# A change to a kernel

A Trainium2 kernel in raw Bass. Each change is traced through the code before it is run; then its result is given, and at the end why.

## The inputs

From the reference program:

~~~python
kernel_name = 'mk_sandwich_d1_jaxref_r4_17c95f'
~~~

The reference program's inputs, by name, type and shape:

~~~text
L0_attn_hidden_states: float32 [2, 2048, 256]
L0_attn_Wq: float32 [256, 256]
L0_attn_bq: float32 [256]
L0_attn_Wk: float32 [256, 256]
L0_attn_bk: float32 [256]
L0_attn_Wv: float32 [256, 256]
L0_attn_bv: float32 [256]
L0_attn_Wo: float32 [768, 256]
L0_attn_bo: float32 [256]
L0_attn_Wg: float32 [256, 3]
L0_attn_bg: float32 [3]
L0_attn_Wc: float32 [1024, 256]
L0_attn_bc: float32 [256]
L0_attn_Ws: float32 [256, 1]
L0_attn_bs: float32 [1]
L0_ffn_wqkv: float32 [2, 256, 1536]
L0_ffn_q_scale: float32 [2, 64]
L0_ffn_k_scale: float32 [2, 64]
L0_ffn_wo: float32 [2, 512, 256]
L0_ffn_ln_g: float32 [2, 256]
L0_ffn_ln_b: float32 [2, 256]
L0_ffn_w1: float32 [2, 256, 1364]
L0_ffn_b1: float32 [2, 1364]
L0_ffn_w2: float32 [2, 682, 256]
L0_ffn_b2: float32 [2, 256]
~~~

## The kernel

This version passes the check below. Parts that the changes do not touch are left out, as marked.

~~~python
from contextlib import ExitStack
import numpy as np
import concourse.bass as bass
from concourse import mybir
ALU = mybir.AluOpType
ACT = mybir.ActivationFunctionType
F32 = mybir.dt.float32
F32R = mybir.dt.float32r
AX_X = mybir.AxisListType.X
P = 128
B, N, D = 2, 2048, 256
DC = D // P
NB = B * N // P
BPB = N // P
GB = 4
NG = NB // GB
GPB = NG // B
GT = GB * P
RATIO, SEL, WIN = 4, 128, 64
NCOMP = N // RATIO
SCALE = 0.25
WK = WIN + WIN // 2
UT = 4 * WIN + WIN // 2
SPREAD = 112
LATE = 2
ROUNDS = SEL // 8
SEGS = 4
NCOM = B * (NCOMP // P)
MADE = 23
BO_GROUPS = (1, 2, 3, 5, 6, 7)
DEPTH, HEADS, DH = 2, 8, 64
INNER = HEADS * DH
QK_SCALE = 8.0
HID = 682
FC = 6
# ... lines 36 to 41 left out
MARK = -3.4e38
# ... lines 43 to 46 left out
def hs_slot(t):
    return t + t // BPB
def build(nc, x0, Wq, bq, Wk, bk, Wv, bv, Wo, bo, Wg, bg, Wc, bc, Ws, bs,
          wqkv, q_scale, k_scale, wo, ln_g, ln_b, w1, b1, w2, b2, rope_base, out):
    with ExitStack() as ctx:
        base = [(nc.sbuf_base + 63) // 64 * 64]
        def place(name, shape, dt=F32):
            size = 4 * int(np.prod(shape[1:]))
            at = base[0]
            base[0] += (size + 31) // 32 * 32
            assert base[0] <= nc.sbuf_top, (name, base[0])
            return nc.alloc_sbuf_tensor_at(name, shape, dt, offset=at)
# ... lines 59 to 64 stand in the diff
        mask_tab = place("mask_tab", [P, 2, P])
        mask_odd = place("mask_odd", [P, 2, P])
        mask_even = place("mask_even", [P, 2, P])
        neg_half = place("neg_half", [P, 16])
        warm = place("warm", [P, 1])
# ... lines 70 to 72 left out
        stage0_base = base[0]
        rope_at = base[0]
        rope = place("rope", [P, BPB, 2, 2, DH])
        wqkv_at = base[0]
# ... lines 77 to 110 left out
        base[0] = rope_at
# ... lines 112 to 115 left out
        base[0] = work_base
# ... lines 117 to 120 left out
        base[0] = wqkv_at
# ... lines 122 to 128 left out
        base[0] = stage0_base
        xnT = place("xnT", [P, DC, B * N])
# ... lines 131 to 133 left out
        wc_sb = place("wc_sb", [P, RATIO * DC, D])
# ... lines 135 to 137 left out
        bqkc_sb = place("bqkc_sb", [P, 3, DC])
        bo_bc = place("bo_bc", [P, D])
        iota1 = place("iota1", [P, P])
        gate = place("gate", [P, NB, 3])
        gsum = place("gsum", [P, NB])
        mask_win = place("mask_win", [P, WK])
        wp_sb = place("wp_sb", [P, 3, DC, D])
        bp_bc = place("bp_bc", [P, 3, D])
        bv_col = place("bv_col", [P, DC])
        after_const = base[0]
        base[0] = max(after_const, work_base)
# ... lines 149 to 165 left out
        base[0] = after_const
# ... lines 167 to 171 left out
        tokT = place("tokT", [P, DC, NCOMP])
        qTc = place("qTc", [P, DC, NCOMP])
        kTc = place("kTc", [P, DC, NCOMP])
        vc = place("vc", [P, NCOMP // P, D])
        pc = place("pc", [P, 2, NCOMP])
        pTc = place("pTc", [P, 2, NCOMP // P, P])
        c_max = place("c_max", [P, NCOM + B, 4])
        co = place("co", [P, NCOM, D])
        tokS = place("tokS", [P, B, DC, P])
        qS = place("qS", [P, B, DC, P])
        kS = place("kS", [P, B, DC, P])
        vS = place("vS", [P, B, D])
        sc_col = place("sc_col", [P, NB])
        sc_row = place("sc_row", [NB, P])
# ... lines 186 to 191 stand in the diff
        count = place("count", [NB, 2, P])
        before_me = place("before_me", [NB, 4])
        rank = place("rank", [NB, 3, P])
# ... lines 195 to 200 stand in the diff
        consts_ready = sem("consts_ready")
        phase_done = sem("phase_done")
        waited = sem("waited")
        HIDDEN = (0, 1, 2, 3, 6, 7, 4, 5)
        EXPED = (0, 1, 2, 3, 6, 4, 7, 5)
# ... lines 206 to 222 left out
        def settle(eng):
            eng.sem_inc(waited, 1)
# ... lines 225 to 234 left out
        w_qk = sem("w_qk")
# ... lines 236 to 247 left out
        x1_made = sem("x1_made")
        x1_stats = sem("x1_stats")
        x1_aggr = sem("x1_aggr")
        x1_step = sem("x1_step")
        x1_root = sem("x1_root")
# ... lines 253 to 258 stand in the diff
        row_made = sem("row_made")
        seg_moved = sem("seg_moved")
        counted = sem("counted")
        ranked = sem("ranked")
        x1_stored = sem("x1_stored")
        hs_moved = sem("hs_moved")
        gate_step = sem("gate_step")
        gate_exp = sem("gate_exp")
# ... lines 267 to 280 left out
        topk_step = sem("topk_step")
        tok_ps = sem("tok_ps")
        tok_ready = sem("tok_ready")
        com_qk_ps = sem("com_qk_ps")
        com_qk = sem("com_qk")
        com_v_ps = sem("com_v_ps")
        com_v = sem("com_v")
        com_s = sem("com_s")
        com_m = sem("com_m")
        com_nm = sem("com_nm")
        com_e = sem("com_e")
        com_f = sem("com_f")
        com_pt_ps = sem("com_pt_ps")
# ... lines 294 to 301 stand in the diff
        bo_added = sem("bo_added")
        raw_attn = sem("raw_attn")
        raw_ffn = sem("raw_ffn")
        split_hi = sem("split_hi")
        wo_loaded = sem("wo_loaded")
        ffn_loaded = sem("ffn_loaded")
        ffn_split = sem("ffn_split")
        sc_made = sem("sc_made")
# ... lines 310 to 384 left out
        def _(sp):
# ... lines 386 to 410 left out
            sp.dma_start(wc_sb[:], Wc.rearrange("(c p) n -> p c n", p=P)).then_inc(w_loaded, 16)
            for g in range(4, NG):
                load_x(g)
            sp.dma_start(wq_sb[:], Wq.rearrange("(c p) n -> p c n", p=P)).then_inc(w_qk, 16)
            sp.dma_start(wk_sb[:], Wk.rearrange("(c p) n -> p c n", p=P)).then_inc(w_qk, 16)
            for i, v in enumerate((bq, bk, bc)):
                sp.dma_start(bqkc_sb[:, i], col(v)).then_inc(w_qk, 16)
            sp.dma_start(bo_bc[:], row_bc(bo)).then_inc(w_qk, 16)
            for started in (v_ready, win_add, x_attn, x_ffn, nT_ps, nT_lo, *out_stored):
                sp.sem_inc(started, 1)
            sp.wait_ge(row_made, 1)
# ... lines 422 to 428 stand in the diff
            end_phase(sp, 1)
            arrive(sp)
            sp.dma_start(wo_sb[:], wo[0].rearrange("(c p) n -> p c n", p=P)).then_inc(wo_loaded, 16)
            for g in range(4):
                sp.dma_start(x0_in[:, g], group_of(x0_b, g)).then_inc(x0_loaded[g], 16)
# ... lines 434 to 438 left out
            def move_group(g):
                sp.wait_ge(x_made, GB * (g + 1))
                shift_down(hs_attn, g * GB + g // GPB, x_sb[:, g * GB:(g + 1) * GB, P:D], GB, hs_moved)
# ... lines 442 to 512 left out
        def _(pool):
# ... lines 514 to 526 left out
            for g in range(NG):
                some = slice(g * GB, (g + 1) * GB)
# ... lines 529 to 538 left out
            pool.affine_select(out=order_tab[:, 0], in_=order_tab[:, 0], compare_op=ALU.is_gt, fill=0.0, base=0,
                               pattern=[[1, NB]], channel_multiplier=-1).then_inc(sc_made, 1)
            pool.affine_select(out=order_tab[:, 1, 0:BPB], in_=order_tab[:, 1, 0:BPB], compare_op=ALU.is_gt, fill=0.0, base=BPB,
                               pattern=[[0, BPB]], channel_multiplier=-1).then_inc(sc_made, 1)
            pool.affine_select(out=order_tab[:, 1, BPB:NB], in_=order_tab[:, 1, BPB:NB], compare_op=ALU.is_ge, fill=0.0, base=-BPB,
                               pattern=[[0, BPB]], channel_multiplier=1).then_inc(sc_made, 1)
            pool.affine_select(out=mask_tab[:, 1], in_=mask_tab[:, 1], compare_op=ALU.is_ge, fill=BIG, base=0,
                               pattern=[[1, P]], channel_multiplier=-1).then_inc(sc_made, 1)
            pool.affine_select(out=mask_even[:, 0], in_=mask_even[:, 0], compare_op=ALU.is_ge, fill=BIG, base=0,
                               pattern=[[-1, P]], channel_multiplier=1).then_inc(sc_made, 1)
            pool.affine_select(out=mask_win[0:WIN], in_=mask_win[0:WIN], compare_op=ALU.is_gt, fill=-BIG, base=WIN,
                               pattern=[[-1, WK]], channel_multiplier=0).then_inc(sc_made, 1)
            pool.wait_ge(sc_made, 16)
            pool.affine_select(out=order_tab[:, 0, BPB:NB], in_=order_tab[:, 0, BPB:NB], compare_op=ALU.is_ge, fill=0.0, base=-BPB,
                               pattern=[[0, BPB]], channel_multiplier=1).then_inc(sc_made, 1)
            pool.affine_select(out=mask_win[WIN:P], in_=mask_win[WIN:P], compare_op=ALU.is_ge, fill=-BIG, base=-WIN // 2,
                               pattern=[[1, WK]], channel_multiplier=0).then_inc(sc_made, 1)
            pool.wait_ge(sc_made, 18)
# ... lines 557 to 566 stand in the diff
            settle(pool)
            for g in BO_GROUPS:
                some = slice(g * GB, (g + 1) * GB)
                pool.tensor_tensor(x_sb[:, some, :], x_sb[:, some, :], bo_bc[:, None, :].broadcast_to([P, GB, D]), ALU.add).then_inc(bo_added, 1)
            await_phase(pool, 1)
            def sum_scales(g):
# ... lines 573 to 577 left out
                pool.tensor_scalar(m_t[:, 0], var, 1.0 + 1e-5, 4e-11, ALU.mult, ALU.add).then_inc(m_step, 1)
# ... lines 579 to 581 left out
                pool.tensor_tensor(m_t[:, 1], m_mv[:, i, :, 0], m_scale[:, i], ALU.mult).then_inc(m_step, 1)
# ... lines 583 to 737 left out
        @block.scalar
        def _(act):
            act.wait_ge(consts_ready, 1)
            act.activation(warm[:], warm[:], ACT.Exp).then_inc(gate_exp, 1)
            def turned_out(g):
# ... lines 743 to 748 stand in the diff
            def qk_out(b):
                for i, (dst, first) in enumerate(((qTc, 4), (kTc, 2 * (1 - b)))):
                    for m in range(DC):
                        act.wait_ge(com_qk_ps, 4 * b + 2 * i + m + 1)
                        act.activation(dst[:, m], bank[:, first + m], ACT.Identity, bias=bqkc_sb[:, i, m:m + 1]).then_inc(com_qk, 1)
            def com_exp(n):
# ... lines 755 to 757 left out
                act.activation(pc[:, n % 2, 0:t_of(n)], bank[:, 4 + n % 2, 0:t_of(n)], ACT.Exp, bias=c_max[:, n, 1:2], scale=SCALE,
                               accum_out=c_max[:, n, 2:3]).then_inc(com_e, 1)
            def com_turned(n):
# ... lines 761 to 763 left out
                act.activation(pTc[:, n % 2, 0:t_of(n) // P], bank[:, 2 + n % 2, 0:t_of(n)].rearrange("p (k q) -> p k q", q=P),
                               ACT.Copy).then_inc(com_pt, 1)
# ... lines 766 to 768 left out
            act.activation(bv_rep[:], bv_col[:, :, None].broadcast_to([P, DC, P]), ACT.Copy).then_inc(wp_ready, 1)
            act.wait_ge(wp_ps, 1)
            act.activation(wvT[:], bank[:, 6].rearrange("p (c m) -> p c m", c=DC), ACT.Copy).then_inc(wp_ready, 1)
            turned_out(2)
            for i in range(3):
                act.wait_ge(wp_ps, 2 + i)
                act.activation(wp_sb[:, i], bank[:, 4 + i].rearrange("p (c n) -> p c n", c=DC), ACT.Copy).then_inc(wp_ready, 1)
            act.wait_ge(wp_ps, 5)
            act.activation(bp_bc[:, 0:2], bank[:, 2].rearrange("p (c n) -> p c n", c=2), ACT.Copy).then_inc(wp_ready, 1)
            act.activation(bp_bc[:, 2], bank[:, 3, 0:D], ACT.Copy).then_inc(wp_ready, 1)
# ... lines 779 to 789 stand in the diff
            com_exp(2)
            com_turned(1)
            com_exp(3)
            tok_out(1, 0)
            com_turned(2)
# ... lines 795 to 815 stand in the diff
                com_turned(NCOM + b)
            end_phase(act, 1)
            def unit_out(k):
                h, u = divmod(k, 4)
# ... lines 820 to 823 left out
                if u < DC:
                    act.activation(qTw[:, h % 2, m, :, 0, :], bank[:, k % 2, 0:4 * WIN].rearrange("p (j t) -> p j t", t=WIN),
                                   ACT.Identity, bias=bqkc_sb[:, 0, m:m + 1])
                    act.activation(qTw[:, h % 2, m, :, 1, :], bank[:, k % 2, WIN // 2:UT].rearrange("p (j t) -> p j t", t=WIN),
                                   ACT.Identity, bias=bqkc_sb[:, 0, m:m + 1]).then_inc(win_qk, 1)
                else:
                    act.activation(kTw[:, h % 2, m], bank[:, k % 2, 0:UT], ACT.Identity, bias=bqkc_sb[:, 1, m:m + 1]).then_inc(win_qk, 1)
# ... lines 831 to 839 left out
            def norm_sum(b):
# ... lines 841 to 844 left out
                act.activation(xs_st[:, r], x_sb[:, b, :], ACT.Identity, bias=m_shift[:, g % 2, r:r + 1],
                               scale=m_scale[:, g % 2, r:r + 1]).then_inc(m_norm, 1)
            def norm_x1(b):
                g, r = divmod(b, GB)
                act.wait_ge(x1_root, g + 1)
                act.activation(x_sb[:, b, :], x0_in[:, g % 4, r], ACT.Identity, bias=f_shift[:, g % 2, r:r + 1],
                               scale=f_r[:, g % 2, r:r + 1]).then_inc(x_made, 1)
# ... lines 852 to 874 left out
            for lay in range(DEPTH):
# ... lines 876 to 1051 left out
                def norm_hi(n, half):
                    for c in range(DC):
                        act.wait_ge(nT_ps, 1 + n + 1)
                        act.activation(h_hi[:, half, c], bank[:, 6 + c], ACT.Identity, bias=ln_gb[:, 1, c:c + 1],
                                       scale=ln_gb[:, 0, c:c + 1]).then_inc(nT_hi, 1)
                def norm_apply(n, g):
# ... lines 1058 to 1060 left out
                    for b in range(GB):
                        t = g * GB + b
                        for c, src in enumerate((x_sb[:, t, 0:P], hs_ffn[:, t + t // BPB, :])):
                            act.activation(hn[:, b, c * P:(c + 1) * P], src, ACT.Identity, bias=n_shift[:, b:b + 1],
                                           scale=rstd[:, b:b + 1]).then_inc(n_norm, 1)
                def last_norm(g, i, load):
# ... lines 1067 to 1070 left out
                    for b in range(GB):
                        act.activation(f_y[:, i, b], x_sb[:, g * GB + b, :], ACT.Identity, bias=l_shift[:, i, b:b + 1],
                                       scale=f_rstd[:, i, b:b + 1]).then_inc(f_norm, 1)
# ... lines 1074 to 1076 left out
                def group(u, i, first, before):
                    g = u * 2 + i
                    k = lay * NG + g
                    for j in range(FC):
# ... lines 1081 to 1095 left out
                        if i == 0 and j == 5 and lay + 1 < DEPTH:
                            act.wait_ge(raw_attn, 16 * (lay + 2))
                            act.activation(wqkv_hi[:, :, bass.ds(u * SHARE, SHARE)], raw[:, 0:2, bass.ds(u * SHARE, SHARE)],
                                           ACT.Copy).then_inc(split_hi, 1)
# ... lines 1100 to 1105 left out
                if not last:
                    act.activation(warm[:], warm[:], ACT.Exp).then_inc(gate_exp, 1)
                    end_phase(act, 4 + 2 * lay)
                else:
                    last_norm(NG - 1, 1, NG // 2)
        @block.tensor
        def _(pe):
            pe.wait_ge(consts_ready, 1)
            def turn(g):
# ... lines 1115 to 1121 stand in the diff
            def marks(g):
                pe.wait_ge(xnT_ready, 2 * (g + 1))
                for t in range(g * GB, (g + 1) * GB):
                    for c in range(DC):
                        mm = pe.matmul(bank[:, 7, 4 * t:4 * t + 4], xnT[:, c, t * P:(t + 1) * P], wsg_sb[:, c], start=(c == 0), stop=(c == DC - 1))
                mm.then_inc(sg_ps, 1)
# ... lines 1128 to 1135 stand in the diff
            def com_qk_of(b, i):
                w_sb, first = ((wq_sb, 4), (wk_sb, 2 * (1 - b)))[i]
                for m in range(DC):
                    for c in range(DC):
                        mm = pe.matmul(bank[:, first + m], w_sb[:, c, m * P:(m + 1) * P], tokT[:, c], start=(c == 0), stop=(c == DC - 1))
                    mm.then_inc(com_qk_ps, 1)
            def com_values(b):
                for kb in range(NCOMP // P):
                    for c in range(DC):
                        mm = pe.matmul(bank[:, 6 + kb // 2, (kb % 2) * D:(kb % 2 + 1) * D], tokT[:, c, kb * P:(kb + 1) * P], wp_sb[:, 0, c],
                                       start=(c == 0), stop=(c == DC - 1))
                mm.then_inc(com_v_ps, 1)
# ... lines 1148 to 1155 stand in the diff
                    pe.wait_ge(com_qk, 4 * (b + 1))
                    qT_of, kT_of = [qTc[:, c, qb * P:(qb + 1) * P] for c in range(DC)], [kTc[:, c] for c in range(DC)]
                if n >= 2:
                    pe.wait_ge(com_e, n - 1)
                for c in range(DC):
                    mm = pe.matmul(bank[:, 4 + n % 2, 0:t_of(n)], qT_of[c], kT_of[c], start=(c == 0), stop=(c == DC - 1))
                mm.then_inc(com_s, 1)
            def com_turn(n):
                pe.wait_ge(com_e, n + 1)
                if n >= 2:
                    pe.wait_ge(com_pt, n - 1)
                for kb in range(t_of(n) // P):
                    tr = pe.transpose(bank[:, 2 + n % 2, kb * P:(kb + 1) * P], pc[:, n % 2, kb * P:(kb + 1) * P], ident[:])
                tr.then_inc(com_pt_ps, 1)
            def com_out(n):
                pe.wait_ge(com_pt, n + 1)
                pe.wait_ge(com_v, n // (NCOMP // P) + 1 if n < NCOM else B + n - NCOM + 1)
                if n >= 2:
                    pe.wait_ge(com_add, n - 1)
                last = t_of(n) // P - 1
                for kb in range(last + 1):
                    v_of = vc[:, kb] if n < NCOM else vS[:, n - NCOM]
                    mm = pe.matmul(bank[:, 6 + n % 2, 0:D], pTc[:, n % 2, kb], v_of, start=(kb == 0), stop=(kb == last))
                mm.then_inc(com_o, 1)
            def select(b):
                pe.wait_ge(sel_made, b + 1)
                for m in range(DC):
                    for c in range(BPB):
                        mm = pe.matmul(bank[:, b, m * P:(m + 1) * P], x_sb[:, b * BPB + c, m * P:(m + 1) * P], sel_m[:, b, c],
                                       start=(c == 0), stop=(c == BPB - 1))
# ... lines 1186 to 1201 stand in the diff
            pe.wait_ge(w_small, 16 * 4)
            marks(0)
            pe.wait_ge(w_prep, 16 * 3)
            for c in range(DC):
                for m in range(DC):
                    tr = pe.transpose(bank[:, 6, (c * DC + m) * P:(c * DC + m + 1) * P], wv_sb[:, m, c * P:(c + 1) * P], ident[:])
            tr.then_inc(wp_ps, 1)
            turn(2)
            marks(1)
            pe.wait_ge(wp_ready, 2)
            for i in range(3):
                for m in range(DC):
                    for c in range(DC):
                        mm = pe.matmul(bank[:, 4 + i, m * D:(m + 1) * D], wvT[:, c, m * P:(m + 1) * P], wo3_sb[:, i * DC + c],
                                       start=(c == 0), stop=(c == DC - 1))
                mm.then_inc(wp_ps, 1)
            for i in range(3):
                for c in range(DC):
                    mm = pe.matmul(bank[:, 2 + i // 2, (i % 2) * D:(i % 2 + 1) * D], bv_rep[:, c], wo3_sb[:, i * DC + c],
                                   start=(c == 0), stop=(c == DC - 1))
            mm.then_inc(wp_ps, 1)
# ... lines 1223 to 1259 stand in the diff
            com_out(2)
            com_turn(3)
            com_out(3)
            pe.wait_ge(tok_ready, 4)
            pe.wait_ge(com_e, 4)
            com_qk_of(1, 0)
            com_qk_of(1, 1)
# ... lines 1267 to 1295 stand in the diff
                com_out(NCOM + b)
            end_phase(pe, 1)
            def token(j):
                return j // BPB * N + j % BPB * WIN
            def unit(k):
                h, u = divmod(k, 4)
                m = u % DC
                w_sb = (wq_sb, wk_sb)[u // DC]
                if k >= 2:
                    pe.wait_ge(win_qk, k - 1)
                for c in range(DC):
                    mm = pe.matmul(bank[:, k % 2, 0:UT], w_sb[:, c, m * P:(m + 1) * P], xnT[:, c, token(4 * h):token(4 * h) + UT],
                                   start=(c == 0), stop=(c == DC - 1))
                mm.then_inc(win_qk_ps, 1)
            def win_values(j):
                if j >= 2:
                    pe.wait_ge(win_v, j - 1)
                for c in range(DC):
                    mm = pe.matmul(bank[0:WK, 2 + j % 2, 0:D], xnT[:, c, token(j):token(j) + WK], wp_sb[:, 2, c], start=(c == 0), stop=(c == DC - 1))
                mm.then_inc(win_v_ps, 1)
            def win_scores(j):
# ... lines 1317 to 1320 left out
                for m in range(DC):
                    mm = pe.matmul(bank[:, 5, 0:WK], qTw[:, i, m, s].rearrange("p a b -> p (a b)"), kTw[:, i, m, s * WIN:s * WIN + WK],
# ... lines 1323 to 1349 left out
            for lay in range(DEPTH):
# ... lines 1351 to 1378 left out
                def project(b, to, done):
# ... lines 1380 to 1409 left out
                    for c in range(DC):
                        pe.matmul(bank[:, to], hT_hi[:, c], wqkv_hi[:, c, cols], start=(c == 0), stop=False)
                        pe.matmul(bank[:, to], hT_hi[:, c], wqkv_lo[:, c, cols], start=False, stop=False)
                        mm = pe.matmul(bank[:, to], hT_lo[:, c], wqkv_hi[:, c, cols], start=False, stop=(c == DC - 1))
# ... lines 1414 to 1434 left out
                def scores(b, part):
# ... lines 1436 to 1475 left out
                    for j in (2 * part, 2 * part + 1):
                        for e in range(2):
                            rows64 = slice(e * DH, (e + 1) * DH)
                            mm = pe.matmul(bank[:, 3 + e, (j % 2) * 2 * P:(j % 2 + 1) * 2 * P], qT[rows64, j],
# ... lines 1480 to 1530 left out
                def values(b, j):
# ... lines 1532 to 1555 left out
                    for c in range(2):
                        for e in range(2):
                            h = 2 * j + e
                            mm = pe.matmul(bank[e * DH:(e + 1) * DH, 7, j * P:(j + 1) * P], v_sb[:, c, h * DH:(h + 1) * DH],
# ... lines 1560 to 1605 left out
                def up(k, j, half, fresh):
# ... lines 1607 to 1613 left out
                    for i, (to, first, n) in enumerate(groups):
# ... lines 1615 to 1617 left out
                        for c in range(DC):
                            pe.matmul(to, w1_hi[:, c, cols], h_hi[:, half, c], start=(c == 0), stop=False)
                            pe.matmul(to, w1_lo[:, c, cols], h_hi[:, half, c], start=False, stop=False)
                            mm = pe.matmul(to, w1_hi[:, c, cols], h_lo[:, half, c], start=False, stop=(c == DC - 1))
                        mm.then_inc((g_ps, a_ps)[i], 1)
                def down(k, j):
# ... lines 1624 to 1627 left out
                    for i in range(GB):
# ... lines 1629 to 1632 left out
                        mm = pe.matmul(to, act_lo[0:w, j % 3, tok], w2_hi[0:w, j], start=False, stop=(j == FC - 1), skip_group_check=True)
# ... lines 1634 to 1662 left out
        def _(dve):
            def x_moments(g):
                dve.wait_ge(x0_loaded[g % 4], 16 * (g // 4 + 1))
                for t in range(g * GB, (g + 1) * GB):
                    dve.bn_stats(l_bst[:, t], x_sb[:, t, :]).then_inc(l_stat_step, 1)
# ... lines 1668 to 1671 left out
            def x_norm(g):
                dve.wait_ge(l_rs, g + 1)
                for t in range(g * GB, (g + 1) * GB):
                    dve.tensor_scalar(x_sb[:, t, :], x_sb[:, t, :], l_mv[:, t, 0:1], l_rstd[:, t:t + 1], ALU.subtract, ALU.mult).then_inc(l_norm, 1)
            def seg_round(r):
                if r == 0:
                    dve.wait_ge(seg_moved, 16)
                else:
                    dve.wait_ge(topk_step, 2 * r)
                dve.max(cand[:, 8 * r:8 * r + 8], seg[:]).then_inc(topk_step, 1)
# ... lines 1682 to 1696 stand in the diff
                    topk.pop(0)()
            def com_values(b):
                dve.wait_ge(com_v_ps, b + 1)
                dve.tensor_tensor(vc[:], bank[:, 6:8].rearrange("p a (k d) -> p (a k) d", d=D),
                                  bp_bc[:, 0][:, None, :].broadcast_to([P, NCOMP // P, D]), ALU.add).then_inc(com_v, 1)
            def com_peak(n):
                dve.wait_ge(com_s, n + 1)
                dve.tensor_reduce(c_max[:, n, 0:1], bank[:, 4 + n % 2, 0:t_of(n)], AX_X, ALU.max).then_inc(com_m, 1)
                dve.wait_ge(com_m, n + 1)
                dve.tensor_scalar(c_max[:, n, 1:2], c_max[:, n, 0:1], -SCALE, None, ALU.mult).then_inc(com_nm, 1)
            def com_weight(n):
                dve.wait_ge(com_e, n + 1)
                dve.reciprocal(c_max[:, n, 3:4], c_max[:, n, 2:3]).then_inc(com_f, 1)
                dve.wait_ge(com_f, 2 * n + 1)
                if n < NCOM:
                    b, qb = divmod(n, NCOMP // P)
                    g_of = gate[:, b * BPB + qb, 0:1]
# ... lines 1714 to 1734 left out
            dve.tensor_tensor(sc_col[:], sg[:, :, 0], bsg_bc[:, 0:1].broadcast_to([P, NB]), ALU.add).then_inc(sg_made, 1)
            dve.tensor_tensor(gate[:], sg[:, :, 1:4], bsg_bc[:, None, 1:4].broadcast_to([P, NB, 3]), ALU.add).then_inc(sg_made, 1)
            dve.wait_ge(row_ps, 1)
            dve.tensor_copy(sc_row[:], bank[0:NB, 0, 0:P]).then_inc(row_made, 1)
            dve.wait_ge(gate_exp, 2)
            dve.tensor_scalar(gate[:], gate[:], 1.0, None, ALU.add).then_inc(gate_step, 1)
            dve.wait_ge(gate_step, 1)
            dve.reciprocal(gate[:], gate[:]).then_inc(gate_step, 1)
            dve.wait_ge(gate_step, 2)
            dve.tensor_reduce(gsum[:], gate[:], AX_X, ALU.add).then_inc(gate_step, 1)
            dve.wait_ge(gate_step, 3)
            dve.tensor_scalar(gsum[:], gsum[:], 1e-6, None, ALU.add).then_inc(gate_step, 1)
            dve.wait_ge(gate_step, 4)
            dve.reciprocal(gsum[:], gsum[:]).then_inc(gate_step, 1)
# ... lines 1749 to 1829 stand in the diff
                com_result(NCOM + b)
            end_phase(dve, 1)
            def win_values(j):
                dve.wait_ge(win_v_ps, j + 1)
                if j >= 2:
                    dve.wait_ge(win_o, j - 1)
                dve.tensor_tensor(vw[0:WK, j % 2], bank[0:WK, 2 + j % 2, 0:D], bp_bc[0:WK, 2, :], ALU.add).then_inc(win_v, 1)
            def win_hide(j):
# ... lines 1838 to 1840 left out
                dve.tensor_tensor_reduce(pw[:, j % 2], bank[:, 5, 0:WK], mask_win[:], -SCALE, 3e38, ALU.add, ALU.min, w_max[:, j % 4, 0:1]).then_inc(win_m, 1)
# ... lines 1842 to 2253 left out
    base = (half + 0.4 * DH).astype(np.float64) / (1.4 * DH)
    scale = base[None, :] ** (((t - N // 2) / 64.0).astype(np.float64))[:, None]
# ... lines 2256 to 2273 left out
~~~

## The check

Each version is built for the chip and then run in the instruction-level simulator with its race detector on. The run must end, and the outputs must be finite and agree with the reference within bounds. A version can fail by a data race, a semaphore race, a deadlock, NaN or inf, wrong values, a read of memory that it has not written, or a refusal by the build. The simulator fills memory that was never written with NaN and refuses most reads of bytes that still belong to an earlier tile.

## Change 1, to the kernel above

~~~diff
--- before.py
+++ after.py
@@ -59,6 +59,7 @@
         def sem(name):
             return ctx.enter_context(nc.semaphore(name))
         x_sb = place("x_sb", [P, NB, D])
+        hs_at = base[0]
         hs_attn = place("hs_attn", [P, NB + B, P])
         hs_ffn = place("hs_ffn", [P, NB + B, P])
         ident = place("ident", [P, P])
@@ -186,6 +187,7 @@
         seg = place("seg", [B * SEGS, N // SEGS])
         cand = place("cand", [B * SEGS, SEL])
         final = place("final", [B, SEGS * SEL])
+        merged = place("merged", [B, SEGS * SEL // 2])
         top8 = place("top8", [B, 8])
         cutoff = place("cutoff", [NB, 1])
         above = place("above", [NB, 2, P])
@@ -195,6 +197,9 @@
         place_row = place("place_row", [NB, P])
         place_col = place("place_col", [P, NB])
         order_tab = place("order_tab", [NB, 2, NB])
+        base[0] = hs_at
+        xr_sb = place("xr_sb", [P, DC, B, RATIO, NCOMP])
+        assert base[0] <= hs_at + 8 * (NB + B) * P
         sel_m = raw[:].rearrange("p a n -> p (a n)")[:, 0:B * BPB * P].rearrange("p (b c n) -> p b c n", b=B, c=BPB)
         bank = ctx.enter_context(nc.psum_tensor("bank", [P, 8, 512], F32))
         x1_dram = nc.dram_tensor("x1_scratch", [NB, P, D], F32, kind="Internal").ap()
@@ -253,6 +258,7 @@
         x_made = sem("x_made")
         xnT_ps = sem("xnT_ps")
         xnT_ready = sem("xnT_ready")
+        xr_ready = sem("xr_ready")
         sg_ps = sem("sg_ps")
         sg_made = sem("sg_made")
         row_ps = sem("row_ps")
@@ -294,8 +300,7 @@
         com_pt = sem("com_pt")
         sel_made = sem("sel_made")
         sel_qk_ps = sem("sel_qk_ps")
-        sel_q = sem("sel_q")
-        sel_k = sem("sel_k")
+        sel_qk = sem("sel_qk")
         com_x = sem("com_x")
         com_o = sem("com_o")
         com_add = sem("com_add")
@@ -422,7 +427,7 @@
             sp.dma_start(seg[:], sc_row[:]).then_inc(seg_moved, 16)
             sp.wait_ge(topk_step, 2 * ROUNDS - 1)
             sp.dma_start(final[:], cand[:]).then_inc(seg_moved, 16)
-            sp.wait_ge(topk_step, 2 * (2 * ROUNDS - 1))
+            sp.wait_ge(topk_step, 2 * (2 * ROUNDS - 1) + 1)
             for b in range(B):
                 sp.dma_start(cutoff[b * BPB:(b + 1) * BPB, :], top8[b:b + 1, 7:8].broadcast_to([1, BPB])).then_inc(seg_moved, 16)
             sp.wait_ge(seg_moved, 64)
@@ -557,10 +562,13 @@
             pool.tensor_copy(mask_odd[:, 0], mask_tab[:, 1]).then_inc(sc_made, 1)
             pool.tensor_copy(mask_odd[:, 1], mask_even[:, 0]).then_inc(sc_made, 1)
             pool.tensor_copy(mask_even[:, 1], mask_tab[:, 1]).then_inc(sc_made, 1)
+            pool.wait_ge(sc_made, MADE - 2)
+            pool.sem_inc(consts_ready, 1)
+            pool.wait_ge(tok_ps, 2 * B)
+            settle(pool)
             pool.memset(hs_attn[:], 0.0).then_inc(sc_made, 1)
             pool.memset(hs_ffn[:], 0.0).then_inc(sc_made, 1)
             pool.wait_ge(sc_made, MADE)
-            pool.sem_inc(consts_ready, 1)
             arrive(pool)
             pool.wait_ge(tok_ps, 4 * B)
             pool.wait_ge(w_qk, 16 * 6)
@@ -743,6 +751,8 @@
                 for c in range(DC):
                     act.wait_ge(xnT_ps, 2 * g + c + 1)
                     act.activation(xnT[:, c, g * GT:(g + 1) * GT], bank[:, c], ACT.Copy).then_inc(xnT_ready, 1)
+                    act.activation(xr_sb[:, c, g // GPB, :, g % GPB * P:(g % GPB + 1) * P],
+                                   bank[:, c].rearrange("p (i r) -> p r i", r=RATIO), ACT.Copy).then_inc(xr_ready, 1)
             def tok_out(b, m):
                 act.wait_ge(tok_ps, 2 * b + m + 1)
                 act.activation(tokT[:, m], bank[:, 2 * (1 - b) + m], ACT.Identity, bias=bqkc_sb[:, 2, m:m + 1]).then_inc(tok_ready, 1)
@@ -779,11 +789,11 @@
             for g in range(3, NG):
                 turned_out(g)
             act.wait_ge(w_qk, 16 * 6)
+            act.wait_ge(sg_made, 2)
+            act.activation(gate[:], gate[:], ACT.Exp, scale=-1.0).then_inc(gate_exp, 1)
             for m in range(DC):
                 tok_out(0, m)
             qk_out(0)
-            act.wait_ge(sg_made, 2)
-            act.activation(gate[:], gate[:], ACT.Exp, scale=-1.0).then_inc(gate_exp, 1)
             com_exp(0)
             com_exp(1)
             com_turned(0)
@@ -795,21 +805,27 @@
             tok_out(1, 1)
             com_turned(3)
             qk_out(1)
+            def sel_out(b):
+                act.wait_ge(tok_ps, 4 + 2 * (b + 1))
+                act.activation(tokS[:, b], bank[:, b, 0:DC * P].rearrange("p (c n) -> p c n", c=DC), ACT.Copy).then_inc(tok_ready, 1)
+            def sel_qk_out(b):
+                act.wait_ge(sel_qk_ps, b + 1)
+                for i, dst in enumerate((qS, kS)):
+                    for m in range(DC):
+                        act.activation(dst[:, b, m], bank[:, b, (DC * i + m) * P:(DC * i + m + 1) * P], ACT.Identity,
+                                       bias=bqkc_sb[:, i, m:m + 1]).then_inc(sel_qk, 1)
             com_exp(4)
             com_exp(5)
             com_turned(4)
             com_exp(6)
             com_turned(5)
+            sel_out(0)
             com_exp(7)
+            sel_out(1)
             com_turned(6)
+            sel_qk_out(0)
             com_turned(7)
-            for b in range(B):
-                act.wait_ge(tok_ps, 4 + 2 * (b + 1))
-                act.activation(tokS[:, b], bank[:, b, 0:DC * P].rearrange("p (c n) -> p c n", c=DC), ACT.Copy).then_inc(tok_ready, 1)
-            for b in range(B):
-                act.wait_ge(sel_qk_ps, b + 1)
-                for m in range(DC):
-                    act.activation(qS[:, b, m], bank[:, 2 + b, m * P:(m + 1) * P], ACT.Identity, bias=bqkc_sb[:, 0, m:m + 1]).then_inc(sel_q, 1)
+            sel_qk_out(1)
             for b in range(B):
                 com_exp(NCOM + b)
             for b in range(B):
@@ -1115,7 +1131,7 @@
                 pe.wait_ge(l_norm, (g + 1) * GB)
                 for c in range(DC):
                     if g:
-                        pe.wait_ge(xnT_ready, 2 * (g - 1) + c + 1)
+                        pe.wait_ge(xr_ready, 2 * (g - 1) + c + 1)
                     for i in range(GB):
                         tr = pe.transpose(bank[:, c, i * P:(i + 1) * P], x_sb[:, g * GB + i, c * P:(c + 1) * P], ident[:])
                     tr.then_inc(xnT_ps, 1)
@@ -1128,8 +1144,7 @@
             def compress(b, n):
                 m, r = divmod(n, RATIO * DC)
                 r, c = divmod(r, DC)
-                xr = xnT[:, c, b * N:(b + 1) * N].rearrange("p (i r) -> p r i", r=RATIO)[:, r]
-                mm = pe.matmul(bank[:, 2 * (1 - b) + m], wc_sb[:, r * DC + c, m * P:(m + 1) * P], xr,
+                mm = pe.matmul(bank[:, 2 * (1 - b) + m], wc_sb[:, r * DC + c, m * P:(m + 1) * P], xr_sb[:, c, b, r],
                                start=(r == 0 and c == 0), stop=(r == RATIO - 1 and c == DC - 1))
                 if r == RATIO - 1 and c == DC - 1:
                     mm.then_inc(tok_ps, 1)
@@ -1148,8 +1163,7 @@
             def com_scores(n):
                 if n >= NCOM:
                     b = n - NCOM
-                    pe.wait_ge(sel_q, 2 * (b + 1))
-                    pe.wait_ge(sel_k, 2 * (b + 1))
+                    pe.wait_ge(sel_qk, 4 * (b + 1))
                     qT_of, kT_of = [qS[:, b, c] for c in range(DC)], [kS[:, b, c] for c in range(DC)]
                 else:
                     b, qb = divmod(n, NCOMP // P)
@@ -1186,16 +1200,16 @@
                     mm.then_inc(tok_ps, 1)
             def sel_project(b):
                 pe.wait_ge(tok_ready, 2 * B + b + 1)
-                pe.wait_ge(com_pt, NCOM)
-                pe.wait_ge(com_e, NCOM)
                 for i, w_sb in enumerate((wq_sb, wk_sb)):
                     for m in range(DC):
                         for c in range(DC):
-                            mm = pe.matmul(bank[:, 2 + 2 * i + b, m * P:(m + 1) * P], w_sb[:, c, m * P:(m + 1) * P], tokS[:, b, c],
+                            mm = pe.matmul(bank[:, b, (DC * i + m) * P:(DC * i + m + 1) * P], w_sb[:, c, m * P:(m + 1) * P], tokS[:, b, c],
                                            start=(c == 0), stop=(c == DC - 1))
                 mm.then_inc(sel_qk_ps, 1)
+            def sel_values(b):
+                pe.wait_ge(sel_qk, 4 * (b + 1))
                 for c in range(DC):
-                    mm = pe.matmul(bank[:, b, DC * P:DC * P + D], tokS[:, b, c], wp_sb[:, 1, c], start=(c == 0), stop=(c == DC - 1))
+                    mm = pe.matmul(bank[:, b, 0:D], tokS[:, b, c], wp_sb[:, 1, c], start=(c == 0), stop=(c == DC - 1))
                 mm.then_inc(com_v_ps, 1)
             turn(0)
             turn(1)
@@ -1223,37 +1237,43 @@
             turn(3)
             marks(2)
             marks(3)
+            turn(4)
+            turn(5)
+            marks(4)
+            turn(6)
+            marks(5)
+            turn(7)
+            marks(6)
+            marks(7)
             pe.wait_ge(w_loaded, 16)
             pe.wait_ge(wp_ready, 7)
-            for n in range(2 * RATIO * DC):
-                compress(0, n)
-                if n % GB == GB - 1:
-                    turn(4 + n // GB)
-                    if n >= GB:
-                        marks(3 + n // GB)
-            marks(NG - 1)
-            pe.wait_ge(tok_ready, 2)
-            pe.wait_ge(w_qk, 16 * 6)
-            com_qk_of(0, 0)
-            pe.wait_ge(sg_made, 2)
-            pe.transpose(bank[0:NB, 0, 0:P], sc_col[:], ident[:]).then_inc(row_ps, 1)
-            com_qk_of(0, 1)
-            com_values(0)
-            pe.wait_ge(row_made, 1)
             filler = [lambda n=n: compress(1, n) for n in range(2 * RATIO * DC)]
             def fill(n):
                 for _ in range(n):
                     filler.pop(0)()
+            for n in range(2 * RATIO * DC):
+                compress(0, n)
+                if n == 3:
+                    pe.wait_ge(sg_made, 2)
+                    pe.wait_ge(xr_ready, 2 * NG)
+                    pe.transpose(bank[0:NB, 0, 0:P], sc_col[:], ident[:]).then_inc(row_ps, 1)
+            pe.wait_ge(row_made, 1)
+            fill(2)
+            pe.wait_ge(tok_ready, 2)
+            pe.wait_ge(w_qk, 16 * 6)
+            com_qk_of(0, 0)
+            com_qk_of(0, 1)
+            com_values(0)
             com_scores(0)
             com_scores(1)
             fill(4)
             com_turn(0)
             com_scores(2)
-            fill(4)
+            fill(3)
             com_out(0)
             com_turn(1)
             com_scores(3)
-            fill(4)
+            fill(3)
             com_out(1)
             com_turn(2)
             fill(4)
@@ -1267,29 +1287,31 @@
             pe.wait_ge(com_add, 4)
             com_values(1)
             com_scores(4)
-            com_scores(5)
-            com_turn(4)
-            com_scores(6)
-            com_out(4)
-            com_turn(5)
-            com_scores(7)
-            com_out(5)
-            com_turn(6)
             pe.wait_ge(consts_ready, 2)
             pe.wait_ge(counted, 4)
             pe.matmul(bank[0:NB, 0, 0:2], order_tab[:, 0], count[:, :, P - 1], start=True, stop=True)
             pe.matmul(bank[0:NB, 0, 2:3], order_tab[:, 1], count[:, 0, P - 1:P], start=True, stop=True).then_inc(row_ps, 1)
+            com_scores(5)
+            com_turn(4)
+            com_scores(6)
+            pe.wait_ge(ranked, 8)
+            pe.transpose(bank[:, 1, 0:NB], place_row[:], ident[0:NB, 0:NB]).then_inc(row_ps, 1)
+            com_out(4)
+            com_turn(5)
+            select(0)
+            com_scores(7)
+            com_out(5)
+            select(1)
+            com_turn(6)
+            sel_project(0)
             com_out(6)
             com_turn(7)
-            pe.wait_ge(ranked, 8)
-            pe.transpose(bank[:, 1, 0:NB], place_row[:], ident[0:NB, 0:NB]).then_inc(row_ps, 1)
+            sel_project(1)
             com_out(7)
-            for b in range(B):
-                select(b)
-            for b in range(B):
-                sel_project(b)
-            for b in range(B):
-                com_scores(NCOM + b)
+            sel_values(0)
+            com_scores(NCOM)
+            sel_values(1)
+            com_scores(NCOM + 1)
             for b in range(B):
                 com_turn(NCOM + b)
             for b in range(B):
@@ -1682,15 +1704,16 @@
                 if r < ROUNDS - 1:
                     dve.wait_ge(topk_step, 2 * r + 1)
                     dve.match_replace(seg[:], cand[:, 8 * r:8 * r + 8], seg[:], MARK).then_inc(topk_step, 1)
+            def merge():
+                dve.wait_ge(seg_moved, 32)
+                lists = final[:].rearrange("b (s two n) -> b s two n", two=2, n=SEL)
+                dve.tensor_tensor(merged[:].rearrange("b (s n) -> b s n", n=SEL), lists[:, :, 0, :], lists[:, :, 1, ::-1], ALU.max).then_inc(topk_step, 1)
             def final_round(r):
-                if r == 0:
-                    dve.wait_ge(seg_moved, 32)
-                else:
-                    dve.wait_ge(topk_step, 2 * ROUNDS - 1 + 2 * r)
-                dve.max(top8[:], final[:]).then_inc(topk_step, 1)
+                dve.wait_ge(topk_step, 2 * ROUNDS + 2 * r)
+                dve.max(top8[:], merged[:]).then_inc(topk_step, 1)
                 if r < ROUNDS - 1:
-                    dve.wait_ge(topk_step, 2 * ROUNDS - 1 + 2 * r + 1)
-                    dve.match_replace(final[:], top8[:], final[:], MARK).then_inc(topk_step, 1)
+                    dve.wait_ge(topk_step, 2 * ROUNDS + 2 * r + 1)
+                    dve.match_replace(merged[:], top8[:], merged[:], MARK).then_inc(topk_step, 1)
             topk = [lambda r=r: seg_round(r) for r in range(ROUNDS)] + [lambda r=r: final_round(r) for r in range(ROUNDS)]
             def rounds(n):
                 for _ in range(n):
@@ -1749,81 +1772,90 @@
             dve.wait_ge(gate_step, 5)
             dve.tensor_tensor(gate[:], gate[:], gsum[:, :, None].broadcast_to([P, NB, 3]), ALU.mult).then_inc(gate_step, 1)
             dve.wait_ge(gate_step, 6)
+            def places():
+                dve.wait_ge(seg_moved, 64)
+                dve.tensor_scalar(above[:, 0], sc_row[:], cutoff[:], None, ALU.is_gt).then_inc(counted, 1)
+                dve.tensor_scalar(above[:, 1], sc_row[:], cutoff[:], None, ALU.is_equal).then_inc(counted, 1)
+                for i in range(2):
+                    dve.wait_ge(counted, 2 + i)
+                    dve.tensor_tensor_scan(count[:, i], above[:, i], above[:, i], 0.0, ALU.add, ALU.max).then_inc(counted, 1)
+            def ranks():
+                dve.wait_ge(row_ps, 2)
+                dve.tensor_copy(before_me[:, 0:3], bank[0:NB, 0, 0:3]).then_inc(ranked, 1)
+                dve.wait_ge(ranked, 1)
+                dve.tensor_scalar(before_me[:, 3:4], before_me[:, 2:3], -1.0, float(SEL), ALU.mult, ALU.add).then_inc(ranked, 1)
+                dve.wait_ge(ranked, 2)
+                dve.wait_ge(counted, 4)
+                dve.tensor_scalar(rank[:, 0], count[:, 1], before_me[:, 1:2], before_me[:, 3:4], ALU.add, ALU.min).then_inc(ranked, 1)
+                dve.tensor_scalar(rank[:, 1], count[:, 1], before_me[:, 1:2], before_me[:, 3:4], ALU.add, ALU.is_le).then_inc(ranked, 1)
+                dve.wait_ge(ranked, 4)
+                dve.scalar_tensor_tensor(rank[:, 2], count[:, 0], before_me[:, 0:1], rank[:, 0], ALU.add, ALU.add).then_inc(ranked, 1)
+                dve.tensor_tensor(rank[:, 1], rank[:, 1], above[:, 1], ALU.mult).then_inc(ranked, 1)
+                dve.wait_ge(ranked, 6)
+                dve.tensor_tensor(rank[:, 1], rank[:, 1], above[:, 0], ALU.add).then_inc(ranked, 1)
+                dve.wait_ge(ranked, 7)
+                dve.tensor_tensor(place_row[:], rank[:, 1], rank[:, 2], ALU.mult).then_inc(ranked, 1)
+            def columns():
+                dve.wait_ge(row_ps, 3)
+                dve.tensor_copy(place_col[:], bank[:, 1, 0:NB]).then_inc(ranked, 1)
+                dve.wait_ge(ranked, 9)
+                dve.wait_ge(consts_ready, 2)
+            def choose(b):
+                dve.tensor_tensor(sel_m[:, b], iota1[:, None, :].broadcast_to([P, BPB, P]),
+                                  place_col[:, b * BPB:(b + 1) * BPB, None].broadcast_to([P, BPB, P]), ALU.is_equal).then_inc(sel_made, 1)
+            def sel_values(b):
+                dve.wait_ge(com_v_ps, B + b + 1)
+                dve.tensor_tensor(vS[:, b], bank[:, b, 0:D], bp_bc[:, 1], ALU.add).then_inc(com_v, 1)
+            def add_com(b):
+                some = slice(b * BPB, b * BPB + NCOMP // P)
+                dve.tensor_tensor(x_sb[:, some, :], x_sb[:, some, :], co[:, b * (NCOMP // P):(b + 1) * (NCOMP // P)], ALU.add).then_inc(com_x, 1)
+            rounds(ROUNDS - 1)
             com_values(0)
             com_peak(0)
             com_peak(1)
-            rounds(5)
+            rounds(1)
             com_weight(0)
             com_peak(2)
+            merge()
             rounds(4)
             com_result(0)
             com_weight(1)
             com_peak(3)
-            rounds(4)
+            rounds(6)
             com_result(1)
             com_weight(2)
-            rounds(3)
+            rounds(4)
             com_result(2)
             com_weight(3)
             com_result(3)
-            rounds(8)
+            rounds(2)
+            places()
             com_values(1)
             com_peak(4)
+            ranks()
             com_peak(5)
-            rounds(1)
             com_weight(4)
+            columns()
+            choose(0)
             com_peak(6)
-            rounds(2)
             com_result(4)
             com_weight(5)
+            choose(1)
             com_peak(7)
-            rounds(5)
             com_result(5)
             com_weight(6)
-            dve.wait_ge(seg_moved, 64)
-            dve.tensor_scalar(above[:, 0], sc_row[:], cutoff[:], None, ALU.is_gt).then_inc(counted, 1)
-            dve.tensor_scalar(above[:, 1], sc_row[:], cutoff[:], None, ALU.is_equal).then_inc(counted, 1)
-            for i in range(2):
-                dve.wait_ge(counted, 2 + i)
-                dve.tensor_tensor_scan(count[:, i], above[:, i], above[:, i], 0.0, ALU.add, ALU.max).then_inc(counted, 1)
-            dve.wait_ge(row_ps, 2)
-            dve.tensor_copy(before_me[:, 0:3], bank[0:NB, 0, 0:3]).then_inc(ranked, 1)
-            dve.wait_ge(ranked, 1)
-            dve.tensor_scalar(before_me[:, 3:4], before_me[:, 2:3], -1.0, float(SEL), ALU.mult, ALU.add).then_inc(ranked, 1)
-            dve.wait_ge(ranked, 2)
-            dve.wait_ge(counted, 4)
-            dve.tensor_scalar(rank[:, 0], count[:, 1], before_me[:, 1:2], before_me[:, 3:4], ALU.add, ALU.min).then_inc(ranked, 1)
-            dve.tensor_scalar(rank[:, 1], count[:, 1], before_me[:, 1:2], before_me[:, 3:4], ALU.add, ALU.is_le).then_inc(ranked, 1)
-            dve.wait_ge(ranked, 4)
-            dve.scalar_tensor_tensor(rank[:, 2], count[:, 0], before_me[:, 0:1], rank[:, 0], ALU.add, ALU.add).then_inc(ranked, 1)
-            dve.tensor_tensor(rank[:, 1], rank[:, 1], above[:, 1], ALU.mult).then_inc(ranked, 1)
-            dve.wait_ge(ranked, 6)
-            dve.tensor_tensor(rank[:, 1], rank[:, 1], above[:, 0], ALU.add).then_inc(ranked, 1)
-            dve.wait_ge(ranked, 7)
-            dve.tensor_tensor(place_row[:], rank[:, 1], rank[:, 2], ALU.mult).then_inc(ranked, 1)
             com_result(6)
             com_weight(7)
-            dve.wait_ge(row_ps, 3)
-            dve.tensor_copy(place_col[:], bank[:, 1, 0:NB]).then_inc(ranked, 1)
-            dve.wait_ge(ranked, 9)
-            dve.wait_ge(consts_ready, 2)
-            for b in range(B):
-                dve.tensor_tensor(sel_m[:, b], iota1[:, None, :].broadcast_to([P, BPB, P]),
-                                  place_col[:, b * BPB:(b + 1) * BPB, None].broadcast_to([P, BPB, P]), ALU.is_equal).then_inc(sel_made, 1)
+            dve.wait_ge(tok_ps, 4 * B)
+            dve.wait_ge(com_add, NCOM - 1)
+            add_com(0)
             com_result(7)
-            for b in range(B):
-                dve.wait_ge(sel_qk_ps, b + 1)
-                for m in range(DC):
-                    dve.tensor_scalar(kS[:, b, m], bank[:, 4 + b, m * P:(m + 1) * P], bqkc_sb[:, 1, m:m + 1], None, ALU.add).then_inc(sel_k, 1)
-                dve.wait_ge(com_v_ps, B + b + 1)
-                dve.tensor_tensor(vS[:, b], bank[:, b, DC * P:DC * P + D], bp_bc[:, 1], ALU.add).then_inc(com_v, 1)
-            for b in range(B):
-                com_peak(NCOM + b)
-            dve.wait_ge(tok_ps, 4 * B)
+            sel_values(0)
+            com_peak(NCOM)
+            sel_values(1)
+            com_peak(NCOM + 1)
             dve.wait_ge(com_add, NCOM)
-            for b in range(B):
-                some = slice(b * BPB, b * BPB + NCOMP // P)
-                dve.tensor_tensor(x_sb[:, some, :], x_sb[:, some, :], co[:, b * (NCOMP // P):(b + 1) * (NCOMP // P)], ALU.add).then_inc(com_x, 1)
+            add_com(1)
             for b in range(B):
                 com_weight(NCOM + b)
             for b in range(B):
~~~

### Trace

1. Hunks in order.
- `hs_at` recorded; `merged` [2,256] placed; `xr_sb` [P,2,2,4,512] placed over `hs_attn`/`hs_ffn`.
- Semaphores: `xr_ready` new, `sel_q`/`sel_k` become `sel_qk`.
- SP: the wait before the cutoff DMAs goes from 62 to 63.
- Pool: `consts_ready` inc moves up behind `MADE - 2`; the hs memsets go behind `tok_ps` 4.
- ACT: second copy into `xr_sb`; gate Exp earlier; `sel_out`, `sel_qk_out` interleaved.
- PE: `turn` waits `xr_ready`; `compress` reads `xr_sb`; selected Q and K go to bank b; `sel_values`; all turns before compress; fills and tail reordered.
- DVE: `merge`, final rounds on `merged`; `places`, `ranks`, `columns`, `choose`, `sel_values`, `add_com` interleaved.

2. Overlay size. `xr_sb` has 2*2*4*512 = 8192 floats, 32768 bytes per partition. The two hs tensors have 2*34*128*4 = 34816, and the assert allows 8*34*128 = 34816. It stays below `ident`. `base[0]` is left low, but the next visible lines place nothing. `merged` grows the stage by 1 KiB; the total cannot be formed.

3. Overlay lifetime. Could a memset wipe `xr_sb` while it is read? The last `compress` of each m increments `tok_ps`, two per batch, so 4 follows all 32 compress matmuls, and PE matmuls complete in order. ACT writes to `xr_sb` are ordered before the last of them by the PE wait `xr_ready` 16. The memsets complete (`sc_made` 23) before `arrive(pool)`, so the layer stages still get zeroed hs after phase 1.

4. `sc_made`: 18 is waited, three tensor_copy make 21 = MADE-2, two memsets make 23. The `consts_ready` inc precedes the `tok_ps` wait, so PE's wait for `consts_ready` 2 does not depend on it. The first increment of `consts_ready` is in lines left out; the wait values 1 and 2 are unchanged.

5. `xr_sb` contents. For group g, bank column 4i+r is token (g%4)*512+4i+r. The write goes to `[c, g//4, r, (g%4)*128+i]`. The old view read token 4k+r at k; k=(g%4)*128+i agrees for g=0, 5 and 7. Both activation operands are [P,4,128].
Readers: before `compress(0, 0)`, `turn(7)` waited `xr_ready` 2*6+2=14, covering groups 0 to 6, and batch 0 needs 0 to 3. Batch 1 fills come after `wait_ge(xr_ready, 2 * NG)` = 16.
Does `xr_ready` also release the xnT copy's read of the bank? The xr copy is later on ACT, whose queue the Trainium skill's PSUM page calls strict FIFO, so the xnT copy comes before it. `marks` still waits `xnT_ready` for the data itself.

6. Banks around compress. Banks 2,3 for batch 0: `wp_ready` 7 covers the bp reads. The row transpose goes into bank 0 at n=3, after `xr_ready` 16. `fill(2)` then writes bank 0 only after `row_made` 1. `com_values(0)` writes 6 and 7; bank 7's marks were consumed, as `sg_made` 2 is waited at n=3. `com_qk_of(0, 1)` writes banks 2,3 after `tok_ready` 2.
Fills: 2+4+3+3+4 = 16, the length of `filler`. Could `tok_out(1,0)` overwrite `tokT` under `com_values(0)`? It needs `tok_ps` 3, made by compress(1,7), in the fill after 6 calls, later on PE than `com_values(0)`.

7. Gate Exp before `tok_out`: it needs `sg_made` 2. DVE makes that from all marks, which PE now issues before compress. DVE waits `row_ps` 1, which needs only `sg_made`, `xr_ready`, weights. No cycle.

8. Top-k counts. 16 segment rounds give 31 increments; SP then moves `final` (`seg_moved` 32); merge makes 32. Final round r waits 32+2r and then 33+2r; r=0 waits for merge, r=15 waits 62 and ends at 63. SP waits 2*31+1 = 63. DVE runs 15+1, merge, then 4+6+4+2 = 16. Order correct, list exhausted exactly. In-place `match_replace` on `merged` and the rewrite of `top8` are each behind the previous count.

9. Is the merge right? Each `cand` row is a descending list of 128. max(A[i], B[127-i]) for two descending lists yields exactly the multiset of the top 128 of the union, ties included. Two pairs per batch give 256 values, and the 128th largest is unchanged. The view splits 512 as s=2, two=2, n=128; row order 4b+s matches. Legality: `[::-1]` needs a step of -1 in the innermost dim. The VectorE page counts step ±1 as an ordinary pattern, so the engine takes it. Both inputs start at partition 0. Whether the builder's slicing accepts a negative step is not shown; it remains a small risk.

10. Bank 0 and 1 in the tail. Count matmuls write bank 0 after `com_scores(4)` waited `com_qk` 8, so ACT has read the K projection from banks 0,1. `ranks` reads bank 0 after `row_ps` 2. Its increments are 1,2,3,4,5,6,7,8; PE waits `ranked` 8 and transposes into bank 1. `columns` reads it after `row_ps` 3, making 9. `select(0)` writes bank 0 after `sel_made` 1, which follows `ranked` 9. `select(1)` writes bank 1 after `sel_made` 2. Both reads are finished by then.
`sel_project(b)` overwrites bank b after `tok_ready` 5 or 6, made by `sel_out(b)`. Columns (2i+m)*128 end at 512. `sel_values(b)` overwrites after `sel_qk` 4 or 8, made by the ACT reads; DVE reads at `com_v_ps` 3 or 4. Banks 2 to 5 are no longer touched by the projection, so the dropped `com_e` and `com_pt` waits have no bank to guard; `com_scores(8)` still waits `com_e` 7.

11. Deadlock trace of the tail. DVE `places` needs `seg_moved` 64, fed by its own rounds. PE has `com_values(1)` and `com_scores(4)` ahead of the `counted` wait, and DVE reaches `places` after `com_result(3)`. `ranks` needs `row_ps` 2, issued once `counted` is 4. PE `com_scores(6)` needs `com_e` 5, from peak(4), which precedes `ranks`. `ranked` 8 frees the transpose; DVE passes `columns`, `choose(0)`, peak(6). ACT: exp(6), turned(5), `sel_out(0)` needs `select(0)`. PE issues `select(0)` before `com_scores(7)`; `com_out(5)` needs turned(5), which precedes `sel_out(0)`. `choose(1)` comes after `com_result(4)`, fed by `com_out(4)`. exp(7) needs peak(7), fed by `com_scores(7)`. `sel_out(1)` needs `select(1)`, ahead of `com_turn(6)`. `sel_qk_out(0)` follows turned(6) and needs `sel_project(0)`; `com_turn(7)` then feeds turned(7), and `sel_qk_out(1)` needs `sel_project(1)`, which needs only `tok_ready` 6. PE `com_out(7)` needs `com_add` 6, from `com_result(5)`. All advance.

12. x_sb. `add_com(0)` writes blocks 0 to 3 after `tok_ps` 8, when both selects have read x_sb, and after `com_add` 7, which covers co[0:4]. `add_com(1)` writes blocks 16 to 19 after `com_add` 8. Those are groups 0 and 4, outside `BO_GROUPS`. `sel_m` lies in `raw`, whose placement is left out; it is now written earlier, but every printed order to its readers holds.

13. Weighing. No printed count, bank or overlay breaks. The riskiest new access is `xr_sb` over the hs tensors, closed by `pool.wait_ge(tok_ps, 2 * B)`; next are the negative-step slice in `merge` and the earlier writes to `raw`. The forecast is a pass.

Verdict before the run: it passes the check (chance of passing: 85 in 100).

### Result

The version passed the check.

## Why change 1 passed

A near version deadlocked:

~~~text
DeadlockException: Deadlock detected!
simulate(): machine quiescent with 6 timeline(s) still parked — deadlock:
  Core 0: PE waits for ACT, ACT waits for PE.
  The program has branches, so an instruction said to be still to come may never run.
  Core 0: PE is stuck at I-5017 (EventSemaphore, just before kernel.py:1192): com_pt (Sem168) is 4 and must be >= 5. ACT I-2082 (Activation, kernel.py:774) would add 1, but comes 2 instructions after I-2079, where ACT is stuck; 5 more instructions would add to it.
[cut]
~~~

From that version to this one:

~~~diff
--- before.py
+++ after.py
@@ -817,14 +817,14 @@
             com_exp(4)
             com_exp(5)
-            sel_out(0)
             com_turned(4)
             com_exp(6)
+            com_turned(5)
+            sel_out(0)
+            com_exp(7)
             sel_out(1)
-            com_turned(5)
-            com_exp(7)
+            com_turned(6)
             sel_qk_out(0)
-            com_turned(6)
+            com_turned(7)
             sel_qk_out(1)
-            com_turned(7)
             for b in range(B):
                 com_exp(NCOM + b)
~~~

The easiest break is a cycle between the interleaved PE and ACT queues in the tail. `sel_out(0)` waits `tok_ps` 6, which only `select(0)` supplies. PE issues `com_out(4)`, `com_turn(5)`, `select(0)` in that order, and `com_out(4)` starts with `pe.wait_ge(com_pt, n + 1)`, that is 5.

The passing ACT order has `com_turned(4)` and `com_turned(5)` ahead of `sel_out(0)`. PE therefore gets `com_pt` 5, passes `com_out(4)`, and reaches `select(0)` without needing anything behind `sel_out(0)`.

The near version put `sel_out(0)` before `com_turned(4)`. Its message fits: PE is stuck with `com_pt` 4 where 5 is needed, and the ACT instruction that would add 1 (I-2082) stands 2 after I-2079, where ACT is stuck. I-2079 is most likely the `sel_out(0)` activation or its wait on `tok_ps`, as the printed part of the message does not name that semaphore.

The near order also had `sel_out(1)` before `com_turned(5)`. Since `select(1)` follows `com_out(5)`, which needs `com_pt` 6, that is a second cycle of the same kind (not run on its own).

The deciding rule comes from code and message: each engine's queue stops at an unmet wait, so an increment behind that wait cannot release the other engine.

The trace in hindsight. The forecast was right. Step 11 comes near it: it states that `com_out(5)` "needs turned(5), which precedes `sel_out(0)`", an order that the near version lacked too, and it follows `sel_out(1)` and both `sel_qk_out` calls; it does not state the order that decided, `com_turned(4)`, which `com_out(4)` needs, ahead of `sel_out(0)`.

Recounted: 2+4+3+3+4 = 16 fills, 4+6+4+2 = 16 final rounds ending at `topk_step` 63, and `sc_made` 21 before the two memsets.

Step 9 left open whether the builder takes `[::-1]`; the build did. Steps 2 and 12 rested partly on left-out lines, the space total and the placement of `raw`. The pass settles both for the build and the simulator; it settles nothing about the chip.

To carry over. When work is interleaved into two engines' queues, check for each moved wait that every increment the other engine needs before it issues the awaited instruction stands ahead of that wait.
